# A change to a kernel

A Trainium2 kernel in raw Bass. Each change is traced through the code before it is run; then its result is given, and at the end why.

## The inputs

From the reference program:

~~~python
kernel_name = 'mk_xattn_ffn_d1_seqx_r2_36c7b2'
~~~

The reference program's inputs, by name, type and shape:

~~~text
x: float32 [32, 100, 512]
ctx_1024: float32 [32, 722, 512]
L0_xattn_WQ: float32 [512, 512]
L0_xattn_WK: float32 [512, 512]
L0_xattn_WV: float32 [512, 512]
L0_xattn_Wfc: float32 [512, 512]
L0_xattn_bfc: float32 [512]
L0_ffn_gate_w: float32 [16, 512]
L0_ffn_Wg: float32 [16, 1024, 512]
L0_ffn_Wu: float32 [16, 1024, 512]
L0_ffn_Wd: float32 [16, 512, 1024]
L0_ffn_Ws_g: float32 [1024, 512]
L0_ffn_Ws_u: float32 [1024, 512]
L0_ffn_Ws_d: float32 [512, 1024]
~~~

## The kernel

This version passes the check below. Parts that the changes do not touch are left out, as marked.

~~~python
from contextlib import ExitStack
import numpy as np
import concourse.bass as bass
from concourse import mybir
P = 128
B, SQ, D = 32, 100, 512
NH = 16
DK = D // NH
KC = D // P
HC = P // DK
TOK = B * SQ
GB = 4
GT = GB * SQ
NG = B // GB
E = 16
# ... lines 16 to 18 left out
SLOTS = B * CAP
# ... lines 20 to 32 left out
AX = mybir.AxisListType
ds = bass.ds
def ge(eng, sem, value):
    if not isinstance(value, int) or value > 0:
        eng.wait_ge(sem, value)
def ge_apart(eng, passed, sem, value):
    ge(eng, sem, value)
    if not isinstance(value, int):
        eng.sem_inc(passed, 1)
class Halves:
    def __init__(self, ctx, nc, name, shape):
        self.hi = ctx.enter_context(nc.sbuf_tensor(name + "_hi", shape, f32r))
        self.lo = ctx.enter_context(nc.sbuf_tensor(name + "_lo", shape, f32r))
def product(nc, out, lhs, rhs, li, ri, first, last):
    nc.tensor.matmul(out, lhs.hi[li], rhs.hi[ri], start=first, stop=False)
    nc.tensor.matmul(out, lhs.hi[li], rhs.lo[ri], start=False, stop=False)
    return nc.tensor.matmul(out, lhs.lo[li], rhs.hi[ri], start=False, stop=last)
def low_part(eng, lo, whole, hi):
    return eng.tensor_tensor(lo, whole, hi.bitcast(f32), ALU.subtract)
def attention(nc, t, logits):
    ctx = ExitStack()
    with ctx:
        def sb(name, shape, dt=f32):
            return ctx.enter_context(nc.sbuf_tensor(name, shape, dt))
        def sem(name):
            return ctx.enter_context(nc.semaphore(name))
        w = {m: Halves(ctx, nc, "w" + m, [P, KC, D]) for m in "kqvo"}
        xin = sb("xin", [SQ, GB, D])
        xn = sb("xn", [SQ, D])
        xT = Halves(ctx, nc, "xT", [P, KC, GT])
        craw = sb("craw", [P, KC, GT])
        cT = Halves(ctx, nc, "cT", [P, KC, GT])
        qT = Halves(ctx, nc, "qT", [P, KC, GT])
        kT = Halves(ctx, nc, "kT", [P, KC, GT])
        kbd = Halves(ctx, nc, "kbd", [P, KC, HC * SQ])
        v = [Halves(ctx, nc, f"v{i}", [SQ, D]) for i in range(2)]
        probs = sb("probs", [P, 2, NH * SQ])
        pT = Halves(ctx, nc, "pT", [SQ, KC, HC * SQ])
        yT = Halves(ctx, nc, "yT", [P, KC, SQ])
        xres = sb("xres", [SQ, D])
        x2 = sb("x2", [SQ, 2, D])
        xn2 = sb("xn2", [SQ, D])
        x2T = Halves(ctx, nc, "x2T", [P, KC, GT])
        gate = Halves(ctx, nc, "gate", [P, KC, E])
        gate_raw = sb("gate_raw", [P, KC, E])
        lgT = sb("lgT", [E, GT])
        ident = sb("ident", [P, P])
        own = sb("own", [P, HC])
        mask = sb("mask_sb", [SQ, SQ])
        bias = sb("bias_sb", [SQ, D])
        stats1 = sb("stats1", [SQ, 2, 6])
        stats2 = sb("stats2", [SQ, 2, 6])
        mv1 = sb("mv1", [SQ, 2, 2])
        mv2 = sb("mv2", [SQ, 2, 2])
        half = sb("half", [SQ, 1])
        peak = sb("peak", [SQ, 2, NH])
        total = sb("total", [SQ, 2, NH])
        A = ctx.enter_context(nc.psum_tensor("psA", [P, KC, 512], f32))
        Bk = [ctx.enter_context(nc.psum_tensor(f"psB{i}", [P, 512], f32)) for i in range(2)]
        C = ctx.enter_context(nc.psum_tensor("psC", [P, 512], f32))
        Dk = ctx.enter_context(nc.psum_tensor("psD", [P, 512], f32))
# ... lines 94 to 96 left out
        w_hi, w_lo = sem("w_hi"), sem("w_lo")
        gate_hi, gate_lo = sem("gate_hi"), sem("gate_lo")
        setup = sem("setup")
        x_in = [sem(f"x_in{i}") for i in range(GB)]
        ctx_in = sem("ctx_in")
        xres_in = sem("xres_in")
        ln1_stats, ln1_mv, ln1_eps, ln1_rstd, xn_done = (sem(s) for s in
            ("ln1_stats", "ln1_mv", "ln1_eps", "ln1_rstd", "xn_done"))
        xt_full, xT_hi, xT_lo = sem("xt_full"), sem("xT_hi_s"), sem("xT_lo_s")
        ctx_hi, ctx_lo = sem("ctx_hi"), sem("ctx_lo")
# ... lines 107 to 114 stand in the diff
            ("ln2_stats", "ln2_mv", "ln2_eps", "ln2_rstd", "xn2_done"))
        x2t_full, x2T_hi, x2T_lo = sem("x2t_full"), sem("x2T_hi_s"), sem("x2T_lo_s")
        LG_full, lgT_done, LGt_full, lg_done = (sem(s) for s in
            ("LG_full", "lgT_done", "LGt_full", "lg_done"))
        x2_out = [sem(f"x2_out{i}") for i in range(2)]
        xn2_out = sem("xn2_out")
        x2T_out = sem("x2T_out")
        WS = 2 * len("kqvo")
        def stage(j):
            return probs[:, j % 2, 0:2 * D].rearrange("p (k n) -> p k n", k=2)
        def part(m, j):
# ... lines 126 to 137 stand in the diff
            with eng.Fori(1, NG - 2) as g:
                for b in range(GB):
                    step(g, b)
            for g in (NG - 2, NG - 1):
                for b in range(GB):
                    step(g, b)
            for b in range(3):
                step(NG, b)
        dve_passed, pool_passed, pe_passed = sem("dve_passed"), sem("pool_passed"), sem("pe_passed")
        block = ctx.enter_context(nc.Block())
        @block.sync
        def _(sp):
            def load_x(m, slot):
                sp.dma_start(xin[:, slot, :], t.x[ds(m * SQ, SQ), :]).then_inc(x_in[slot], 16)
# ... lines 152 to 154 left out
            def load_ctx(g):
                sp.dma_start(craw[:, :, :], t.ctxT.rearrange("(k p) n -> p k n", p=P)
                             [:, :, ds(g * GT, GT)]).then_inc(ctx_in, 16)
# ... lines 158 to 162 left out
            for m in range(2, GB):
                load_x(m, m)
            for j in range(2, WS):
                ge(sp, w_lo, j - 1)
                load_w(j)
                if j == 3:
                    sp.wait_ge(xn_done, 1)
                    load_x(4, 0)
            sp.dma_start(mask[:, :], t.mask).then_inc(consts_in, 16)
            sp.dma_start(bias[:, :], t.bfc.partition_broadcast(SQ)).then_inc(consts_in, 16)
            sp.dma_start(gate_raw[:, :, :], t.gateT.rearrange("(k p) n -> p k n", p=P)).then_inc(gate_in, 16)
            sp.wait_ge(ctx_lo, GB)
            load_ctx(1)
            for m in range(5, 8):
                sp.wait_ge(xn_done, m - 3)
                load_x(m, m % GB)
            def step(g, b):
                n = g * GB + b
                if has(n + 8) and not (isinstance(g, int) and g >= NG - 2):
                    ge(sp, xn_done, n + 5)
                    load_x(n + 8, b)
                if has(n - 2):
                    sp.wait_ge(x2_done, n - 1)
                    sp.dma_start(t.x2[ds((n - 2) * SQ, SQ), :], x2[:, b % 2, :]).then_inc(x2_out[b % 2], 16)
                    sp.wait_ge(xn2_done, n - 1)
                    sp.dma_start(t.xn2[ds((n - 2) * SQ, SQ), :], xn2[:, :]).then_inc(xn2_out, 16)
                if has(n - 1):
                    ge(sp, x2_done, n - 1)
                    sp.dma_start(xres[:, :], t.x[ds((n - 1) * SQ, SQ), :]).then_inc(xres_in, 16)
                if b == 2 and has(n - 6):
                    sp.wait_ge(x2T_lo, n - 2)
                    for side, dst in ((x2T.hi, t.x2T_hi), (x2T.lo, t.x2T_lo)):
                        sp.dma_start(dst[:, :, ds((g - 1) * GT, GT)], side[:, :, :].bitcast(f32)).then_inc(x2T_out, 16)
                if b == 3 and not (isinstance(g, int) and g >= NG - 2):
                    sp.wait_ge(ctx_lo, n + 5)
# ... lines 198 to 202 left out
            sp.wait_ge(x2T_out, 32 * NG)
        @block.gpsimd
        def _(pool):
            pool.memset(ident[:, :], 0.0).then_inc(setup, 1)
            pool.memset(half[:, :], -0.5).then_inc(setup, 1)
            pool.wait_ge(setup, 2)
            pool.affine_select(out=ident[:, :], in_=ident[:, :], compare_op=ALU.not_equal, fill=1.0,
                               base=0, pattern=[[-1, P]], channel_multiplier=1).then_inc(setup, 1)
            def rstd(mv, slot, stat, eps_done, done, count):
                ge_apart(pool, pool_passed, stat, count)
                var = mv[:, slot, 1:2]
                pool.tensor_scalar(var, var, EPS, None, ALU.add).then_inc(eps_done, 1)
                pool.wait_ge(eps_done, count)
                pool.tensor_tensor(var, var, half[:, :], ALU.pow).then_inc(done, 1)
            def ctx_split(m, b):
# ... lines 218 to 226 stand in the diff
                                   .broadcast_to([P, KC, HC, SQ]),
                                   own[:, :].unsqueeze(1).unsqueeze(3).broadcast_to([P, KC, HC, SQ]),
                                   ALU.mult).then_inc(kbd_lo, 1)
            rstd(mv1, 0, ln1_mv, ln1_eps, ln1_rstd, 1)
            pool.memset(kbd.hi[:, :, :].bitcast(f32), 0.0).then_inc(setup, 1)
            pool.memset(own[:, :], 0.0).then_inc(setup, 1)
            pool.wait_ge(setup, 5)
            pool.affine_select(out=own[:, :], in_=own[:, :], compare_op=ALU.is_ge, fill=1.0, base=-DK,
                               pattern=[[-DK, HC]], channel_multiplier=1).then_inc(setup, 1)
            pool.wait_ge(setup, 6)
            pool.affine_select(out=own[:, :], in_=own[:, :], compare_op=ALU.is_ge, fill=0.0, base=0,
                               pattern=[[-DK, HC]], channel_multiplier=1).then_inc(setup, 1)
            for b in range(GB):
# ... lines 240 to 272 stand in the diff
            def copy(out, in_):
                return nc.scalar.activation(out, in_, ACT.Copy)
            def w_split(j):
                act.wait_ge(w_in[j % 2], 16 * (j // 2 + 1))
                copy(part(w["kqvo"[j // 2]].hi, j), stage(j)).then_inc(w_hi, 1)
            def xT_split(m, b):
                act.wait_ge(xt_full, m + 1)
                copy(xT.hi[:, :, b * SQ:(b + 1) * SQ], C[:, 0:KC * SQ].rearrange("p (k n) -> p k n", k=KC))\
                    .then_inc(xT_hi, 1)
            def ctx_split(m, b, g):
                if b == 0:
                    act.wait_ge(ctx_in, 16 * (g + 1))
                s = slice(b * SQ, (b + 1) * SQ)
                copy(cT.hi[:, :, s], craw[:, :, s]).then_inc(ctx_hi, 1)
            def kbd_split(n, b):
                for j in range(HC):
                    q = slice(DK * j, DK * (j + 1))
                    last = copy(kbd.hi[q, :, j * SQ:(j + 1) * SQ], kT.hi[q, :, b * SQ:(b + 1) * SQ].bitcast(f32))
                last.then_inc(kbd_hi, 1)
            for j in range(2):
                w_split(j)
            for b in range(GB):
                ctx_split(b, b, 0)
                xT_split(b, b)
                if b < 3:
                    w_split(2 * b + 2)
                    w_split(2 * b + 3)
# ... lines 300 to 348 stand in the diff
                    for j in range(HC):
# ... lines 350 to 355 stand in the diff
            def w_split(j):
                dve.wait_ge(w_hi, j + 1)
                low_part(nc.vector, part(w["kqvo"[j // 2]].lo, j), stage(j), part(w["kqvo"[j // 2]].hi, j)).then_inc(w_lo, 1)
            def ln1_first(m, slot, g_loads):
                dve.wait_ge(x_in[slot], 16 * g_loads)
                nc.vector.bn_stats(stats1[:, 0, :], xin[:, slot, :]).then_inc(ln1_stats, 1)
                ge(dve, xn_done, m - 1)
                ge_apart(dve, dve_passed, ln1_stats, m + 1)
                nc.vector.bn_aggr(mv1[:, slot % 2, :], stats1[:, 0, :]).then_inc(ln1_mv, 1)
            def ln1_second(m, slot):
                dve.wait_ge(ln1_rstd, m + 1)
                ge(dve, xt_full, m)
                nc.vector.tensor_scalar(xn[:, :], xin[:, slot, :], mv1[:, slot % 2, 0:1],
                                        mv1[:, slot % 2, 1:2], ALU.subtract, ALU.mult).then_inc(xn_done, 1)
            def xT_split(m, b):
                dve.wait_ge(xT_hi, m + 1)
                s = slice(b * SQ, (b + 1) * SQ)
                low_part(nc.vector, xT.lo[:, :, s], C[:, 0:KC * SQ].rearrange("p (k n) -> p k n", k=KC),
                         xT.hi[:, :, s]).then_inc(xT_lo, 1)
            ln1_first(0, 0, 1)
            ln1_second(0, 0)
            for b in range(GB):
                w_split(2 * b)
                ln1_first(b + 1, (b + 1) % GB, 1 + (b + 1) // GB)
                w_split(2 * b + 1)
                xT_split(b, b)
                ln1_second(b + 1, (b + 1) % GB)
# ... lines 383 to 419 stand in the diff
                    stored = g * 2 + b // 2 - 1
                    ge(dve, x2_out[b % 2], 16 * stored)
                    nc.vector.tensor_tensor(x2[:, b % 2, :], Dk[0:SQ, :], xres[:, :], ALU.add).then_inc(x2_done, 1)
                    dve.wait_ge(x2_done, n - 1)
# ... lines 424 to 457 stand in the diff
            def turn(src, dst_full):
                for k in range(KC):
                    last = nc.tensor.transpose(C[:, k * SQ:(k + 1) * SQ], src[:, k * P:(k + 1) * P], ident[0:SQ, 0:SQ])
                last.then_inc(dst_full, 1)
            pe.wait_ge(setup, 3)
            for b in range(GB):
# ... lines 464 to 526 stand in the diff
                    pe.wait_ge(y_lo, n - 1)
                    if has(n):
                        pe.wait_ge(v_lo, n + 1)
                    else:
                        pe.wait_ge(x2_done, n - 2)
                    for c in range(KC):
# ... lines 533 to 570 stand in the diff
    with ctx:
        def sb(name, shape, dt=f32):
            return ctx.enter_context(nc.sbuf_tensor(name, shape, dt))
        def sem(name):
            return ctx.enter_context(nc.semaphore(name))
        RG, RD = 4, 4
        gu_raw = sb("gu_raw", [P, RG, 2 * KC * P])
        dn_raw = sb("dn_raw", [P, RD, D])
        gu = Halves(ctx, nc, "gu", [P, FC, 2 * KC * P])
        dn = Halves(ctx, nc, "dn", [P, FC, D])
        xT = [Halves(ctx, nc, "xT0", [P, KC, N0]), Halves(ctx, nc, "xT1", [P, KC, SLOTS])]
# ... lines 582 to 585 left out
        ident = sb("ident2", [P, P])
        prob = sb("prob", [SQ, B, E])
# ... lines 588 to 595 left out
        idx = sb("idx", [P, XT_N * E], u32)
        wgt = sb("wgt", [P, XT_N * E])
# ... lines 598 to 601 left out
        Y = [ctx.enter_context(nc.psum_tensor(f"psY{i}", [P, 512], f32)) for i in range(4)]
        X = Y[3]
# ... lines 604 to 611 left out
        summed = sem("summed2")
# ... lines 613 to 616 left out
        xt_full, x_hi, x_lo = sem("xt_full2"), sem("x_hi"), sem("x_lo")
# ... lines 618 to 644 left out
        dve_passed, pool_passed, pe_passed = sem("dve_passed"), sem("pool_passed"), sem("pe_passed")
        block = ctx.enter_context(nc.Block())
        @block.sync
        def _(sp):
# ... lines 649 to 656 left out
            def load_tokens(p, par):
                n, _ = spec(p)
                ge(sp, gu_full, FC * (p - 1))
                for dst, src in ((xT[par].hi, t.x2T_hi), (xT[par].lo, t.x2T_lo)):
                    sp.dma_start(dst[:, :, 0:n].bitcast(f32), src[:, :, ds(shared_row(p), n)]).then_inc(xt_in[par], 16)
# ... lines 662 to 677 left out
        def _(pool):
            pool.dma_start(row_base[:, :], t.row_base).then_inc(row_base_in, 16)
            pool.memset(ident[:, :], 0.0).then_inc(ident_done, 1)
# ... lines 681 to 683 left out
            def shared(p, par):
                for i in range(spec(p)[1]):
                    ge_apart(pool, pool_passed, base_out[i], 16 * p)
                    pool.dma_start(out_tile[:, i, :], t.x2[ds(shared_row(p) + i * P, P), :]).then_inc(base_in[i], 16)
# ... lines 688 to 703 left out
                for i in range(spec(p)[1]):
                    ge_apart(pool, pool_passed, summed, tiles_before(p) + i + 1)
                    pool.dma_start(t.out[ds(shared_row(p) + i * P, P), :], out_tile[:, i, :]).then_inc(base_out[i], 16)
# ... lines 707 to 711 left out
            def gather(e):
                for i in range(XT_N):
                    ge_apart(pool, pool_passed, gathered[i], 16 * e)
                pool.tensor_copy(idx_gather[:, :].unsqueeze(2), of_expert(idx, e)).then_inc(idx_gather_set, 1)
# ... lines 716 to 721 left out
            def expert(e, par):
# ... lines 723 to 727 left out
                pool.tensor_copy(idx_scatter[:, :].unsqueeze(2), of_expert(idx, e)).then_inc(idx_scatter_set, 1)
                ge_apart(pool, pool_passed, idx_scatter_set, e + 1)
                for i in range(XT_N):
                    ge_apart(pool, pool_passed, eo_done, XT_N * e + i + 1)
                    pool.indirect_dma_start(t.out, bass.IndirectOffsetOnAxis(ap=idx_scatter[:, i:i + 1], axis=0),
                                            out_tile[:, i, :], None, compute_op=ALU.add).then_inc(scattered, 16)
            passes(pool, shared, expert)
            pool.wait_ge(scattered, 16 * XT_N * E)
# ... lines 736 to 739 left out
        def _(pe):
# ... lines 741 to 765 left out
            def outputs_read(pe, p):
                if isinstance(p, int) and p == 0:
                    return
                if p_is_expert[0]:
                    e = p - SH
                    if isinstance(e, int) and e == 0:
                        pe.wait_ge(summed, tiles_before(SH))
# ... lines 773 to 815 left out
        def _(act):
            def copy(out, in_):
                return nc.scalar.activation(out, in_, ACT.Copy)
# ... lines 819 to 956 left out
def build(nc, t):
    nc_ctx = ExitStack()
    with nc_ctx:
        logits = nc_ctx.enter_context(nc.sbuf_tensor("logits", [SQ, B * E], f32))
        attention(nc, t, logits)
        feed_forward(nc, t, logits)
def kernel(x, ctx_1024, L0_xattn_WQ, L0_xattn_WK, L0_xattn_WV, L0_xattn_Wfc, L0_xattn_bfc, L0_ffn_gate_w,
# ... lines 964 to 992 left out
    t.wgu, t.wdn, t.mask, t.row_base = ap["wgu"], ap["wdn"], ap["mask"], ap["row_base"]
    t.out = nc.dram_tensor("out", (TOK, D), f32, kind="ExternalOutput").ap()
    t.x2 = nc.dram_tensor("after_attention", (TOK, D), f32, kind="Internal").ap()
    t.xn2 = nc.dram_tensor("after_attention_normed", (TOK, D), f32, kind="Internal").ap()
    t.x2T_hi = nc.dram_tensor("normed_turned_hi", (P, KC, TOK), f32, kind="Internal").ap()
    t.x2T_lo = nc.dram_tensor("normed_turned_lo", (P, KC, TOK), f32, kind="Internal").ap()
# ... lines 999 to 1003 left out
~~~

## The check

Each version is built for the chip and then run in the instruction-level simulator with its race detector on. The run must end, and the outputs must be finite and agree with the reference within bounds. A version can fail by a data race, a semaphore race, a deadlock, NaN or inf, wrong values, a read of memory that it has not written, or a refusal by the build. The simulator fills memory that was never written with NaN and refuses most reads of bytes that still belong to an earlier tile. The race detector takes semaphore waits and drains, with what follows from them, as order. Queue order serves between TensorE's matmuls and transposes, except in the row-tile case below; on another engine it does not order a compute instruction's write after an earlier compute instruction's read, whatever the distance. It also counts as data races, when nothing orders them, two engines on one PSUM bank and 32-partition quadrant, reads included; two matmuls from different row tiles of one tiling mode into one bank and quadrant; and two Pool instructions in which different Q7 cores both read or both write the same 16 partitions, the cores being counted from each operand's start partition. A wait on an engine's compute instruction covers its earlier compute instructions. Most reads of SBUF or PSUM bytes last written under another tensor's name are refused, padding included.

## Change 1, to the kernel above

~~~diff
--- before.py
+++ after.py
@@ -107,8 +107,8 @@
         B_full, B_act, B_dve = sem("B_full"), sem("B_act"), sem("B_dve")
         kbd_hi, kbd_lo = sem("kbd_hi_s"), sem("kbd_lo_s")
         V_full, v_hi, v_lo = sem("V_full"), sem("v_hi"), sem("v_lo")
-        S_full, masked, peaked, shifted, exped, summed, inverted, normed = (sem(s) for s in
-            ("S_full", "masked", "peaked", "shifted", "exped", "summed", "inverted", "normed"))
+        S_full, masked, peaked, shift_done, exped, inverted, normed = (sem(s) for s in
+            ("S_full", "masked", "peaked", "shift_done", "exped", "inverted", "normed"))
         PV_full, y_hi, y_lo = sem("PV_full"), sem("y_hi"), sem("y_lo")
         O_full, biased, x2_done = sem("O_full"), sem("biased"), sem("x2_done")
         ln2_stats, ln2_mv, ln2_eps, ln2_rstd, xn2_done = (sem(s) for s in
@@ -126,12 +126,17 @@
             return m[:, 2 * (j % 2):2 * (j % 2) + 2, :]
         def has(n):
             return not isinstance(n, int) or 0 <= n < B
-        def kq_groups(g):
-            return min(g + 1, NG) if isinstance(g, int) else g + 1
+        def has_next(g, b):
+            return b == GB - 1 and not (isinstance(g, int) and g >= NG - 1)
+        def uses_before(g, b):
+            return 2 * KC * (min(g + 1, NG) if isinstance(g, int) else g + 1) + KC * (GB * g + b - 1)
+        def uses_p(g, b, c):
+            return uses_before(g, b) + (c + 2 if c >= 2 and has_next(g, b) else c) + 1
         def uses_kq(g, i):
-            return 8 * g + (4 * (4 * g - 1) if not isinstance(g, int) or g else 0) + i + 1
-        def uses_p(g, b, c):
-            return 8 * kq_groups(g) + 4 * (4 * g + b - 1) + c + 1
+            return uses_before(g, GB - 1) + (2, 3, 6, 7, 8, 9, 10, 11)[i] + 1
+        def uses_kq_of(g, i):
+            return i + 1 if isinstance(g, int) and g == 0 else uses_kq(g - 1, i)
+        HH = NH // 2
         def groups(eng, step):
             for b in range(GB):
                 step(0, b)
@@ -218,9 +223,7 @@
                 pool.wait_ge(ctx_hi, m + 1)
                 s = slice(b * SQ, (b + 1) * SQ)
                 low_part(nc.gpsimd, cT.lo[:, :, s], craw[:, :, s], cT.hi[:, :, s]).then_inc(ctx_lo, 1)
-            def kbd_split(g_of, n, b):
-                if b == 0:
-                    pool.wait_ge(B_dve, uses_kq(g_of, KC - 1))
+            def kbd_split(n, b):
                 ge(pool, S_full, n)
                 pool.tensor_tensor(kbd.lo[:, :, :].rearrange("p c (j k) -> p c j k", j=HC),
                                    kT.lo[:, :, b * SQ:(b + 1) * SQ].bitcast(f32).unsqueeze(2)
@@ -240,33 +243,37 @@
                 rstd(mv1, (b + 1) % 2, ln1_mv, ln1_eps, ln1_rstd, b + 2)
                 ctx_split(b, b)
             pool.wait_ge(setup, 7)
+            pool.wait_ge(B_dve, KC)
+            kbd_split(0, 0)
+            def normalise(n, b, half):
+                heads = slice(half * HH, (half + 1) * HH)
+                scores = probs[0:SQ, b % 2, :].rearrange("p (h k) -> p h k", h=NH)[:, heads, :]
+                pool.wait_ge(inverted, 2 * n + half + 1)
+                pool.tensor_tensor(scores, scores, total[:, b % 2, heads].unsqueeze(2).broadcast_to([SQ, HH, SQ]),
+                                   ALU.mult).then_inc(normed, 1)
             def step(g, b):
                 n = g * GB + b
-                if has(n) and b == 0:
-                    kbd_split(g, n, b)
                 if has(n + 4):
                     ctx_split(n + 4, b)
+                if has(n) and b < GB - 1:
+                    kbd_split(n + 1, b + 1)
                 if has(n - 2):
                     if isinstance(g, int) and g == 0 and b == 2:
                         pool.wait_ge(consts_in, 32)
                     pool.wait_ge(xres_in, 16 * (n - 1))
                     xr = xres[:, :]
                     pool.tensor_tensor(xr, xr, bias[:, :], ALU.add).then_inc(biased, 1)
-                scores = probs[0:SQ, b % 2, :].rearrange("p (h k) -> p h k", h=NH)
-                if has(n):
-                    pool.wait_ge(peaked, n + 1)
-                    pool.tensor_tensor(scores, scores, peak[:, b % 2, :].unsqueeze(2).broadcast_to([SQ, NH, SQ]),
-                                       ALU.subtract).then_inc(shifted, 1)
-                if has(n) and b < GB - 1:
-                    kbd_split(g, n + 1, b + 1)
-                if has(n + 5):
-                    rstd(mv1, (b + 1) % 2, ln1_mv, ln1_eps, ln1_rstd, n + 6)
+                if has_next(g, b):
+                    pool.wait_ge(B_dve, uses_kq(g, KC - 1))
+                    kbd_split(n + 1, 0)
                 if has(n - 2):
                     rstd(mv2, b % 2, ln2_mv, ln2_eps, ln2_rstd, n - 1)
                 if has(n):
-                    pool.wait_ge(inverted, n + 1)
-                    pool.tensor_tensor(scores, scores, total[:, b % 2, :].unsqueeze(2).broadcast_to([SQ, NH, SQ]),
-                                       ALU.mult).then_inc(normed, 1)
+                    normalise(n, b, 0)
+                if has(n + 5):
+                    rstd(mv1, (b + 1) % 2, ln1_mv, ln1_eps, ln1_rstd, n + 6)
+                if has(n):
+                    normalise(n, b, 1)
             groups(pool, step)
         @block.scalar
         def _(act):
@@ -300,49 +307,76 @@
             act.wait_ge(gate_in, 16)
             copy(gate.hi[:, :, :], gate_raw[:, :, :]).then_inc(gate_hi, 1)
             act.wait_ge(setup, 5)
+            def kq_hi(i, use):
+                act.wait_ge(B_full, use)
+                copy((kT if i < KC else qT).hi[:, i % KC, :], Bk[i % 2][:, 0:GT]).then_inc(B_act, 1)
+            def v_split(b, n):
+                act.wait_ge(V_full, n + 1)
+                ge(act, PV_full, n - 1)
+                copy(v[b % 2].hi[:, :], Dk[0:SQ, :]).then_inc(v_hi, 1)
+            for i in range(2 * KC):
+                kq_hi(i, i + 1)
+                if i == KC - 1:
+                    act.wait_ge(B_act, KC)
+                    kbd_split(0, 0)
+            v_split(0, 0)
+            def exponentials(n, b, c):
+                if c % 2 == 0:
+                    act.wait_ge(shift_done, 2 * n + c // 2 + 1)
+                for h in range(c * HC, (c + 1) * HC):
+                    scores = probs[0:SQ, b % 2, h * SQ:(h + 1) * SQ]
+                    last = nc.scalar.activation(scores, scores, ACT.Exp, bias=peak[:, b % 2, h:h + 1], scale=DK ** -0.5,
+                                                accum_out=total[:, b % 2, h:h + 1])
+                if c % 2:
+                    last.then_inc(exped, 1)
+            def p_hi(g, b, c):
+                act.wait_ge(B_full, uses_p(g, b, c))
+                copy(pT.hi[:, c, :], Bk[c % 2][0:SQ, 0:HC * SQ]).then_inc(B_act, 1)
+            def x2T_split(g, b, n):
+                act.wait_ge(x2t_full, n - 2)
+                o = (b + 1) % GB
+                if o == 0 and not (isinstance(g, int) and g == 0):
+                    ge(act, x2T_out, 32 * g)
+                copy(x2T.hi[:, :, o * SQ:(o + 1) * SQ],
+                     C[:, 0:KC * SQ].rearrange("p (k n) -> p k n", k=KC)).then_inc(x2T_hi, 1)
+            def logits_turned_in(g):
+                act.wait_ge(LG_full, g)
+                copy(lgT[:, :], C[0:E, 0:GT]).then_inc(lgT_done, 1)
+            def logits_out(g):
+                act.wait_ge(LGt_full, g)
+                copy(logits[:, ds((g - 1) * GB * E, GB * E)], C[0:SQ, 0:GB * E]).then_inc(lg_done, 1)
             def step(g, b):
                 n = g * GB + b
-                if has(n) and b == 0:
-                    for i in range(KC):
-                        act.wait_ge(B_full, uses_kq(g, i))
-                        copy(kT.hi[:, i, :], Bk[i % 2][:, 0:GT]).then_inc(B_act, 1)
-                    act.wait_ge(B_act, uses_kq(g, KC - 1))
-                    ge(act, S_full, n)
-                    kbd_split(n, b)
-                    for i in range(KC):
-                        act.wait_ge(B_full, uses_kq(g, KC + i))
-                        copy(qT.hi[:, i, :], Bk[i % 2][:, 0:GT]).then_inc(B_act, 1)
-                if has(n):
-                    act.wait_ge(V_full, n + 1)
-                    ge(act, PV_full, n - 1)
-                    copy(v[b % 2].hi[:, :], Dk[0:SQ, :]).then_inc(v_hi, 1)
                 if has(n + 4):
-                    xT_split(n + 4, b)
                     ctx_split(n + 4, b, g + 1)
-                if has(n - 1):
-                    ge(act, PV_full, n - 1)
-                    for c in range(KC):
-                        act.wait_ge(B_full, uses_p(g, b, c))
-                        copy(pT.hi[:, c, :], Bk[c % 2][0:SQ, 0:HC * SQ]).then_inc(B_act, 1)
                 if has(n) and b < GB - 1:
                     act.wait_ge(S_full, n + 1)
                     kbd_split(n + 1, b + 1)
+                if has(n - 1):
+                    ge(act, PV_full, n - 1)
+                    for c in (0, 1):
+                        p_hi(g, b, c)
+                if has(n - 7) and b == 3:
+                    logits_turned_in(g)
                 if has(n):
-                    act.wait_ge(shifted, n + 1)
-                    scores = probs[0:SQ, b % 2, :]
-                    nc.scalar.activation(scores, scores, ACT.Exp, scale=DK ** -0.5).then_inc(exped, 1)
-                if has(n - 3):
-                    act.wait_ge(x2t_full, n - 2)
-                    o = (b + 1) % GB
-                    if o == 0 and not (isinstance(g, int) and g == 0):
-                        ge(act, x2T_out, 32 * g)
-                    copy(x2T.hi[:, :, o * SQ:(o + 1) * SQ],
-                         C[:, 0:KC * SQ].rearrange("p (k n) -> p k n", k=KC)).then_inc(x2T_hi, 1)
-                if has(n - 6) and b == 2:
-                    act.wait_ge(LG_full, g)
-                    copy(lgT[:, :], C[0:E, 0:GT]).then_inc(lgT_done, 1)
-                    act.wait_ge(LGt_full, g)
-                    copy(logits[:, ds((g - 1) * GB * E, GB * E)], C[0:SQ, 0:GB * E]).then_inc(lg_done, 1)
+                    exponentials(n, b, 0)
+                if has_next(g, b):
+                    for i in (0, 1):
+                        kq_hi(i, uses_kq(g, i))
+                if has(n - 7) and b == 3:
+                    logits_out(g)
+                if has(n - 1):
+                    for c in (2, 3):
+                        p_hi(g, b, c)
+                if has_next(g, b):
+                    for i in (2, 3):
+                        kq_hi(i, uses_kq(g, i))
+                    act.wait_ge(B_act, uses_kq(g, KC - 1))
+                    kbd_split(n + 1, 0)
+                if has(n):
+                    exponentials(n, b, 1)
+                if has(n + 4):
+                    xT_split(n + 4, b)
                 if has(n - 1):
                     act.wait_ge(PV_full, n)
                     ge(act, O_full, n - 1)
@@ -350,6 +384,25 @@
                         q = slice(DK * j, DK * (j + 1))
                         last = copy(yT.hi[q, :, :], A[q, :, j * SQ:(j + 1) * SQ])
                     last.then_inc(y_hi, 1)
+                if has_next(g, b):
+                    for i in (4, 5):
+                        kq_hi(i, uses_kq(g, i))
+                if has(n - 3) and b == 3:
+                    x2T_split(g, b, n)
+                if has(n):
+                    exponentials(n, b, 2)
+                if has(n + 1):
+                    v_split(b + 1, n + 1)
+                if has_next(g, b):
+                    for i in (6, 7):
+                        kq_hi(i, uses_kq(g, i))
+                if has(n - 3) and b < 3:
+                    x2T_split(g, b, n)
+                if has(n):
+                    exponentials(n, b, 3)
+                if isinstance(g, int) and g == NG and b == 2:
+                    logits_turned_in(g)
+                    logits_out(g)
             groups(act, step)
         @block.vector
         def _(dve):
@@ -383,37 +436,65 @@
             dve.wait_ge(gate_hi, 1)
             low_part(nc.vector, gate.lo[:, :, :], gate_raw[:, :, :], gate.hi[:, :, :]).then_inc(gate_lo, 1)
             dve.wait_ge(consts_in, 32)
+            def kq_lo(i, use):
+                side = kT if i < KC else qT
+                dve.wait_ge(B_act, use)
+                low_part(nc.vector, side.lo[:, i % KC, :], Bk[i % 2][:, 0:GT], side.hi[:, i % KC, :]).then_inc(B_dve, 1)
+            def v_split(b, n):
+                dve.wait_ge(v_hi, n + 1)
+                low_part(nc.vector, v[b % 2].lo[:, :], Dk[0:SQ, :], v[b % 2].hi[:, :]).then_inc(v_lo, 1)
+            for i in range(2 * KC):
+                kq_lo(i, i + 1)
+            v_split(0, 0)
+            def peaks(g, n, b, half):
+                heads = slice(half * HH, (half + 1) * HH)
+                chunks = slice(half * KC // 2, (half + 1) * KC // 2)
+                scores = probs[0:SQ, b % 2, :].rearrange("p (h k) -> p h k", h=NH)[:, heads, :]
+                top = peak[:, b % 2, heads]
+                if half == 0:
+                    dve.wait_ge(S_full, n + 1)
+                    if not (isinstance(g, int) and g == 0 and b < 2):
+                        dve.wait_ge(B_full, uses_p(g, b - 1, 3) if b else uses_p(g - 1, 3, 3))
+                nc.vector.tensor_tensor(
+                    scores.rearrange("p (c j) k -> p c j k", j=HC),
+                    A[0:SQ, chunks, 0:HC * SQ].rearrange("p c (j k) -> p c j k", j=HC),
+                    mask[:, :].unsqueeze(1).unsqueeze(1).broadcast_to([SQ, KC // 2, HC, SQ]),
+                    ALU.add).then_inc(masked, 1)
+                dve.wait_ge(masked, 2 * n + half + 1)
+                nc.vector.tensor_reduce(top, scores, AX.X, ALU.max).then_inc(peaked, 1)
+                dve.wait_ge(peaked, 2 * n + half + 1)
+                nc.vector.tensor_scalar(top, top, -DK ** -0.5, None, ALU.mult).then_inc(shift_done, 1)
+            def invert(n, b, half):
+                heads = slice(half * HH, (half + 1) * HH)
+                dve.wait_ge(exped, 2 * n + half + 1)
+                nc.vector.reciprocal(total[:, b % 2, heads], total[:, b % 2, heads]).then_inc(inverted, 1)
+            def p_lo(g, b, c):
+                dve.wait_ge(B_act, uses_p(g, b, c))
+                low_part(nc.vector, pT.lo[:, c, :], Bk[c % 2][0:SQ, 0:HC * SQ], pT.hi[:, c, :]).then_inc(B_dve, 1)
+            def x2T_split(b, n):
+                dve.wait_ge(x2T_hi, n - 2)
+                o = (b + 1) % GB
+                low_part(nc.vector, x2T.lo[:, :, o * SQ:(o + 1) * SQ],
+                         C[:, 0:KC * SQ].rearrange("p (k n) -> p k n", k=KC),
+                         x2T.hi[:, :, o * SQ:(o + 1) * SQ]).then_inc(x2T_lo, 1)
             def step(g, b):
                 n = g * GB + b
-                bank = Bk
-                if has(n) and b == 0:
-                    for i in range(2 * KC):
-                        dve.wait_ge(B_act, uses_kq(g, i))
-                        side = kT if i < KC else qT
-                        low_part(nc.vector, side.lo[:, i % KC, :], bank[i % 2][:, 0:GT], side.hi[:, i % KC, :])\
-                            .then_inc(B_dve, 1)
                 if has(n):
-                    dve.wait_ge(v_hi, n + 1)
-                    low_part(nc.vector, v[b % 2].lo[:, :], Dk[0:SQ, :], v[b % 2].hi[:, :]).then_inc(v_lo, 1)
-                scores = probs[0:SQ, b % 2, :].rearrange("p (h k) -> p h k", h=NH)
+                    peaks(g, n, b, 0)
+                if has(n - 1):
+                    for c in (0, 1):
+                        p_lo(g, b, c)
                 if has(n):
-                    dve.wait_ge(S_full, n + 1)
-                    if not (isinstance(g, int) and g == 0 and b < 2):
-                        m_g, m_b = (g, b - 1) if b else (g - 1, 3)
-                        dve.wait_ge(B_full, uses_p(m_g, m_b, 3))
-                    nc.vector.tensor_tensor(
-                        scores.rearrange("p (c j) k -> p c j k", c=KC),
-                        A[0:SQ, :, 0:HC * SQ].rearrange("p c (j k) -> p c j k", j=HC),
-                        mask[:, :].unsqueeze(1).unsqueeze(1).broadcast_to([SQ, KC, HC, SQ]),
-                        ALU.add).then_inc(masked, 1)
-                    dve.wait_ge(masked, n + 1)
-                    nc.vector.tensor_reduce(peak[:, b % 2, :], scores, AX.X, ALU.max).then_inc(peaked, 1)
-                if has(n + 4):
-                    xT_split(n + 4, b)
+                    peaks(g, n, b, 1)
+                if has_next(g, b):
+                    for i in (0, 1):
+                        kq_lo(i, uses_kq(g, i))
                 if has(n - 1):
-                    for c in range(KC):
-                        dve.wait_ge(B_act, uses_p(g, b, c))
-                        low_part(nc.vector, pT.lo[:, c, :], bank[c % 2][0:SQ, 0:HC * SQ], pT.hi[:, c, :]).then_inc(B_dve, 1)
+                    for c in (2, 3):
+                        p_lo(g, b, c)
+                if has_next(g, b):
+                    for i in (2, 3):
+                        kq_lo(i, uses_kq(g, i))
                 if has(n - 2):
                     dve.wait_ge(O_full, n - 1)
                     dve.wait_ge(biased, n - 1)
@@ -424,34 +505,40 @@
                     nc.vector.bn_stats(stats2[:, 0, :], x2[:, b % 2, :]).then_inc(ln2_stats, 1)
                     ge_apart(dve, dve_passed, ln2_stats, n - 1)
                     nc.vector.bn_aggr(mv2[:, b % 2, :], stats2[:, 0, :]).then_inc(ln2_mv, 1)
+                if has(n):
+                    invert(n, b, 0)
+                if has(n + 4):
+                    xT_split(n + 4, b)
                 if has(n + 5):
-                    o = (b + 1) % GB
-                    ln1_first(n + 5, o, g + 2 + (b + 1) // GB)
-                if has(n - 3):
-                    dve.wait_ge(x2T_hi, n - 2)
-                    o = (b + 1) % GB
-                    low_part(nc.vector, x2T.lo[:, :, o * SQ:(o + 1) * SQ],
-                             C[:, 0:KC * SQ].rearrange("p (k n) -> p k n", k=KC),
-                             x2T.hi[:, :, o * SQ:(o + 1) * SQ]).then_inc(x2T_lo, 1)
-                if has(n):
-                    dve.wait_ge(exped, n + 1)
-                    nc.vector.tensor_reduce(total[:, b % 2, :], scores, AX.X, ALU.add).then_inc(summed, 1)
-                    dve.wait_ge(summed, n + 1)
-                    nc.vector.reciprocal(total[:, b % 2, :], total[:, b % 2, :]).then_inc(inverted, 1)
+                    ln1_first(n + 5, (b + 1) % GB, g + 2 + (b + 1) // GB)
+                if has(n - 1):
+                    dve.wait_ge(y_hi, n)
+                    for j in range(HC):
+                        q = slice(DK * j, DK * (j + 1))
+                        last = low_part(nc.vector, yT.lo[q, :, :], A[q, :, j * SQ:(j + 1) * SQ], yT.hi[q, :, :])
+                    last.then_inc(y_lo, 1)
+                if has_next(g, b):
+                    for i in (4, 5):
+                        kq_lo(i, uses_kq(g, i))
                 if has(n + 5):
                     ln1_second(n + 5, (b + 1) % GB)
+                if has(n - 3) and b == 3:
+                    x2T_split(b, n)
+                if has(n + 1):
+                    v_split(b + 1, n + 1)
+                if has_next(g, b):
+                    for i in (6, 7):
+                        kq_lo(i, uses_kq(g, i))
                 if has(n - 2):
                     dve.wait_ge(ln2_rstd, n - 1)
                     ge(dve, x2t_full, n - 2)
                     ge(dve, xn2_out, 16 * (n - 2))
                     nc.vector.tensor_scalar(xn2[:, :], x2[:, b % 2, :], mv2[:, b % 2, 0:1],
                                             mv2[:, b % 2, 1:2], ALU.subtract, ALU.mult).then_inc(xn2_done, 1)
-                if has(n - 1):
-                    dve.wait_ge(y_hi, n)
-                    for j in range(HC):
-                        q = slice(DK * j, DK * (j + 1))
-                        last = low_part(nc.vector, yT.lo[q, :, :], A[q, :, j * SQ:(j + 1) * SQ], yT.hi[q, :, :])
-                    last.then_inc(y_lo, 1)
+                if has(n - 3) and b < 3:
+                    x2T_split(b, n)
+                if has(n):
+                    invert(n, b, 1)
             groups(dve, step)
         @block.tensor
         def _(pe):
@@ -464,63 +551,86 @@
                 pe.wait_ge(xn_done, b + 1)
                 ge(pe, xT_lo, b)
                 turn(xn, xt_full)
+            def kq(i, use):
+                if not isinstance(use, int) or use > 2:
+                    pe.wait_ge(B_dve, use - 2)
+                weights, moving = (w["k"], cT) if i < KC else (w["q"], xT)
+                for k in range(KC):
+                    last = product(nc, Bk[i % 2][:, 0:GT], weights, moving,
+                                   (slice(None), k, slice((i % KC) * P, (i % KC + 1) * P)),
+                                   (slice(None), k, slice(None)), k == 0, k == KC - 1)
+                last.then_inc(B_full, 1)
+            def values(b):
+                tokens = slice(b % GB * SQ, (b % GB + 1) * SQ)
+                for k in range(KC):
+                    last = product(nc, Dk[0:SQ, :], cT, w["v"], (slice(None), k, tokens),
+                                   (slice(None), k, slice(None)), k == 0, k == KC - 1)
+                last.then_inc(V_full, 1)
+            pe.wait_ge(ctx_lo, GB)
+            pe.wait_ge(w_lo, 2)
+            for i in range(KC):
+                kq(i, i + 1)
+            pe.wait_ge(xT_lo, GB)
+            pe.wait_ge(w_lo, 4)
+            for i in range(KC, 2 * KC):
+                kq(i, i + 1)
+            pe.wait_ge(w_lo, 6)
+            values(0)
+            def p_turn(g, b, n, c):
+                if c % 2 == 0:
+                    pe.wait_ge(normed, 2 * (n - 1) + c // 2 + 1)
+                pe.wait_ge(B_dve, uses_p(g, b, c) - 2)
+                for j in range(HC):
+                    h = c * HC + j
+                    last = nc.tensor.transpose(Bk[c % 2][0:SQ, j * SQ:(j + 1) * SQ],
+                                               probs[0:SQ, (b + 1) % 2, h * SQ:(h + 1) * SQ], ident[0:SQ, 0:SQ])
+                last.then_inc(B_full, 1)
+            def x2_turn(g, b, n):
+                pe.wait_ge(xn2_done, n - 2)
+                if has(n + 4):
+                    pe.wait_ge(xT_lo, n + 5)
+                else:
+                    ge(pe, x2T_lo, n - 3)
+                    ge(pe, lg_done, g if b == 3 else g - 1)
+                turn(xn2, x2t_full)
+            def router(g, n):
+                pe.wait_ge(x2T_lo, GB * g)
+                if not isinstance(g, int) or g == 1:
+                    pe.wait_ge(gate_lo, 1)
+                for k in range(KC):
+                    last = product(nc, C[0:E, 0:GT], gate, x2T, (slice(None), k, slice(None)),
+                                   (slice(None), k, slice(None)), k == 0, k == KC - 1)
+                last.then_inc(LG_full, 1)
+            def router_turn(g):
+                ge_apart(pe, pe_passed, lgT_done, g)
+                for i in range(GB):
+                    last = nc.tensor.transpose(C[0:SQ, i * E:(i + 1) * E], lgT[:, i * SQ:(i + 1) * SQ],
+                                               ident[0:E, 0:E])
+                last.then_inc(LGt_full, 1)
             def step(g, b):
                 n = g * GB + b
                 first_group = isinstance(g, int) and g == 0
-                tokens = slice(b * SQ, (b + 1) * SQ)
-                if has(n) and b == 0:
-                    pe.wait_ge(ctx_lo, n + 4)
-                    if first_group:
-                        pe.wait_ge(w_lo, 2)
-                    for i in range(2 * KC):
-                        if i == KC:
-                            pe.wait_ge(xT_lo, n + 4)
-                            if first_group:
-                                pe.wait_ge(w_lo, 4)
-                        if i >= 2 or not first_group:
-                            pe.wait_ge(B_dve, uses_kq(g, i - 2))
-                        weights, moving = (w["k"], cT) if i < KC else (w["q"], xT)
-                        for k in range(KC):
-                            last = product(nc, Bk[i % 2][:, 0:GT], weights, moving,
-                                           (slice(None), k, slice((i % KC) * P, (i % KC + 1) * P)),
-                                           (slice(None), k, slice(None)), k == 0, k == KC - 1)
-                        last.then_inc(B_full, 1)
-                if has(n):
-                    if first_group and b == 0:
-                        pe.wait_ge(w_lo, 6)
-                    ge(pe, x2_done, n - 2)
-                    if first_group and b in (1, 2):
-                        pe.wait_ge(v_lo, n)
-                    for k in range(KC):
-                        last = product(nc, Dk[0:SQ, :], cT, w["v"], (slice(None), k, tokens),
-                                       (slice(None), k, slice(None)), k == 0, k == KC - 1)
-                    last.then_inc(V_full, 1)
                 if has(n):
                     pe.wait_ge(kbd_hi, n + 1)
                     pe.wait_ge(kbd_lo, n + 1)
                     if b == 0:
-                        pe.wait_ge(B_dve, uses_kq(g, 2 * KC - 1))
+                        pe.wait_ge(B_dve, uses_kq_of(g, 2 * KC - 1))
                     ge(pe, y_lo, n - 1)
                     for c in range(KC):
-                        last = product(nc, A[0:SQ, c, 0:HC * SQ], qT, kbd, (slice(None), c, tokens),
+                        last = product(nc, A[0:SQ, c, 0:HC * SQ], qT, kbd, (slice(None), c, slice(b * SQ, (b + 1) * SQ)),
                                        (slice(None), c, slice(None)), True, True)
                     last.then_inc(S_full, 1)
-                if has(n + 4):
-                    pe.wait_ge(xn_done, n + 5)
-                    ge(pe, x2T_lo, n - 3)
-                    if b == 3:
-                        ge(pe, lg_done, g)
-                    turn(xn, xt_full)
                 if has(n - 1):
-                    pe.wait_ge(normed, n)
-                    for c in range(KC):
-                        pe.wait_ge(B_dve, uses_p(g, b, c - 2))
-                        for j in range(HC):
-                            h = c * HC + j
-                            last = nc.tensor.transpose(Bk[c % 2][0:SQ, j * SQ:(j + 1) * SQ],
-                                                       probs[0:SQ, (b + 1) % 2, h * SQ:(h + 1) * SQ],
-                                                       ident[0:SQ, 0:SQ])
-                        last.then_inc(B_full, 1)
+                    for c in (0, 1):
+                        p_turn(g, b, n, c)
+                if has(n - 7) and b == 3:
+                    router(g, n)
+                if has_next(g, b):
+                    pe.wait_ge(ctx_lo, n + 5)
+                    for i in (0, 1):
+                        kq(i, uses_kq(g, i))
+                if has(n - 7) and b == 3:
+                    router_turn(g)
                 if has(n - 2):
                     if first_group and b == 2:
                         pe.wait_ge(w_lo, 8)
@@ -533,38 +643,48 @@
                         last = product(nc, Dk[0:SQ, :], yT, w["o"], (slice(None), c, slice(None)),
                                        (slice(None), c, slice(None)), c == 0, c == KC - 1)
                     last.then_inc(O_full, 1)
-                if has(n - 3):
-                    pe.wait_ge(xn2_done, n - 2)
-                    if has(n + 4):
-                        pe.wait_ge(xT_lo, n + 5)
-                    else:
-                        ge(pe, x2T_lo, n - 3)
-                        ge(pe, lg_done, g if b == 3 else g - 1)
-                    turn(xn2, x2t_full)
-                if has(n - 6) and b == 2:
-                    pe.wait_ge(x2T_lo, n - 2)
-                    if not isinstance(g, int) or g == 1:
-                        pe.wait_ge(gate_lo, 1)
-                    for k in range(KC):
-                        last = product(nc, C[0:E, 0:GT], gate, x2T, (slice(None), k, slice(None)),
-                                       (slice(None), k, slice(None)), k == 0, k == KC - 1)
-                    last.then_inc(LG_full, 1)
-                    ge_apart(pe, pe_passed, lgT_done, g)
-                    for i in range(GB):
-                        last = nc.tensor.transpose(C[0:SQ, i * E:(i + 1) * E], lgT[:, i * SQ:(i + 1) * SQ],
-                                                   ident[0:E, 0:E])
-                    last.then_inc(LGt_full, 1)
                 if has(n - 1):
-                    pe.wait_ge(B_dve, uses_p(g, b, KC - 1))
+                    for c in (2, 3):
+                        p_turn(g, b, n, c)
+                if has_next(g, b):
+                    for i in (2, 3):
+                        kq(i, uses_kq(g, i))
+                if has(n + 4):
+                    pe.wait_ge(xn_done, n + 5)
+                    ge(pe, x2T_lo, n - 3)
+                    if b == 3:
+                        ge(pe, lg_done, g)
+                    turn(xn, xt_full)
+                if has(n - 1):
                     if has(n):
-                        pe.wait_ge(masked, n + 1)
+                        pe.wait_ge(masked, 2 * n + 2)
                     else:
                         pe.wait_ge(y_lo, n - 1)
                     for c in range(KC):
+                        pe.wait_ge(B_dve, uses_p(g, b, c))
                         last = product(nc, A[:, c, 0:HC * SQ], v[(b + 1) % 2], pT,
                                        (slice(None), slice(c * P, (c + 1) * P)),
                                        (slice(None), c, slice(None)), True, True)
                     last.then_inc(PV_full, 1)
+                if has_next(g, b):
+                    pe.wait_ge(xT_lo, n + 5)
+                    for i in (4, 5):
+                        kq(i, uses_kq(g, i))
+                if has(n - 3) and b == 3:
+                    x2_turn(g, b, n)
+                if has(n + 1):
+                    ge(pe, x2_done, n - 1)
+                    if first_group and b < 2:
+                        pe.wait_ge(v_lo, n + 1)
+                    values(b + 1)
+                if has_next(g, b):
+                    for i in (6, 7):
+                        kq(i, uses_kq(g, i))
+                if has(n - 3) and b < 3:
+                    x2_turn(g, b, n)
+                if isinstance(g, int) and g == NG and b == 2:
+                    router(g, n)
+                    router_turn(g)
             groups(pe, step)
 def feed_forward(nc, t, logits):
     ctx = ExitStack()
~~~

### Trace

1. Hunks in order.
 - Semaphores: `shifted` and `summed` go; `shift_done` arrives.
 - Counters: `kq_groups` goes; `uses_before`, `uses_p`, `uses_kq`, `uses_kq_of`, `has_next` number the uses of the two `Bk` banks.
 - Pool: `kbd_split` loses its B_dve wait; the subtract is dropped; `normalise` runs per half (8 heads) on `probs` and `total`.
 - ACT: group 0's K/Q and v(0) go to a prologue; the next group's K/Q run inside step (g,3); v runs one step ahead; Exp runs per head with `bias=peak` and `accum_out=total`; the router's copies move to b=3.
 - DVE: `peaks` in halves (A banks 0-1, then 2-3), `invert` in halves, K/Q and v low parts moved.
 - PE: same moves; router at (g,3), or at the end of (8,2); PV waits per chunk.

2. Counter. P=128, DK=32, HC=4, KC=4, HH=8. uses_before(g,b)=8·min(g+1, NG)+4(4g+b-1), with NG=8. PE in step (g,3) issues p0,p1,kq0,kq1,p2,p3,kq2..kq7, offsets 0..11. `uses_kq` maps i to 2,3,6,7,8..11; `uses_p` gives 0,1,4,5. Step 1: 8+0, so p0..p3 are uses 9..12. Step 3: uses 17..28; step 4: uses_before=16+12=28, p0 is 29. Step 32: 64+124=188, uses 189..192, the true total 64+128. ACT and DVE issue their copies in that same sequence. Parity follows i%2 and c%2, so `use-2` is always the same bank: counts hold.

3. Do K/Q of g+1 overwrite live data at (g,3)? kT.lo's last reader is Pool's `kbd_split(n)` at step n-1. PE waits `kbd_lo, n+1` before S(n), which precedes kq0; then B_full, ACT, B_act, DVE. kT.hi's last reader, ACT's own copy, is covered through `kbd_hi`. `kbd_split(n+1, 0)` on ACT has no explicit S_full wait, but its B_full wait on kq0 covers S(n) on PE; Pool has `ge(pool, S_full, n)`, here n+1. Pool's wait `uses_kq(g, KC-1)` covers kT.lo; the prologue uses `B_dve, KC`. Ordered.

4. Softmax chain. `peaks` at n waits S_full n+1 and the B_full of p3 in step n-1, which turned probs of n-2, the same parity. For n=2 this is use 12; for n=4, uses_p(0,3,3)=16+5+1=22, the p3 of step 3. That wait implies normed 2(n-2)+2, hence all earlier reads of `peak` and `total` in that slot.
 masked, peaked and shift_done are 2n+1, 2n+2; ACT waits 2n+c//2+1 at c=0 and 2. exped rises after c=1 and c=3; `invert` waits 2n+half+1; Pool the same on inverted; PE waits `normed, 2*(n-1)+c//2+1`. The arithmetic is exp(scale·s - scale·max), with `-DK ** -0.5` parsing as the negative scale. The Trainium skill gives an ACTIVATE a per-partition bias and an accumulator output summed along the free dimension; each head is one 100-element run written to its own `total` column.
 Whether one head's sum could leak into the next is a reset question the Trainium skill does not spell out; the operand is used in its plain form. `total` is written before `invert` reads it.

5. Does `probs` still hold weight staging when `peaks` first writes it? `w_split(6)` and `w_split(7)` on DVE read both slots. S(0) waits `uses_kq_of(0, 7)`=8 on B_dve, a DVE instruction after both, so S_full 1 carries the order back.

6. A banks. PE's PV(n-1) waits `masked, 2*n + 2`, both halves read. S(n+1) waits y_lo n, after ACT then DVE read A, with y_hi between. At n=32 PE waits y_lo 31; S(31) was already masked before PV(30). Closed.

7. v and Dk. values(n+1) in step n waits x2_done n-1, the add of O(n-2). For n=0,1, which have no O, `pe.wait_ge(v_lo, n + 1)` frees Dk. O(n-2) waits v_lo n+1, v(n) having been made in step n-1. v slot (b+1)%2 was read by PV(n-1); ACT's `ge(act, PV_full, n - 1)` called with n+1 waits for n. PV(0) has v_lo 1 from step 0; PV(31) has v_lo 32 from step 31.

8. cT. ACT writes slot b at the start of step n; the last reader values(n) ran in step n-1, and `v_split` waited V_full n+1 there; K of group g is earlier on PE. Pool's low half follows ctx_hi. K of g+1 waits ctx_lo n+5=4g+8. The xT slots of g+1 are written after Q of g, covered by xt_full; Q waits xT_lo n+5.

9. C bank. At (g,3) `router` waits x2T_lo 4g, the count the previous step's x2_turn reaches, and that turn is C's last user. LG, lgT_done g, LGt, lg_done g, then xT's turn waits lg_done g and x2T_lo n-3. x2_turn waits xT_lo n+5, or in the last groups x2T_lo and lg_done. In steps 1 to 3 no x2_turn lies between xT turns: is xT(n+3) read out? xn_done n+5 comes from `ln1_second` in step n-1, after `xT_split` on DVE, and a wait covers earlier instructions. Closed.
 x2T slot 0 is overwritten at (g,3) after the router: ACT waits x2t_full, later on PE than the router, and x2T_out 32g, issued by SP at (g,2). The final router at (8,2) waits x2T_lo 32 after its own step's split.

10. Deadlock walk at (g,3). DVE: peaks0, p0,p1, peaks1, kq0,1, p2,3, kq2,3, x2, invert0, xT, ln1_first, y, kq4,5, ln1_second, x2T, v, kq6,7, xn2, invert1. ACT: ctx, p0,1, LG copy, exp0, kq0,1, LGt copy, p2,3, kq2,3, kbd, exp1, xT, y, kq4,5, x2T, exp2, v, kq6,7, exp3. invert0 needs exp1, which needs nothing later on DVE. Pool's kbd(n+1,0) needs kq3, before x2; rstd mv2 needs x2; normalise0 needs invert0; rstd mv1 needs ln1_first; then ln1_second needs that. PE's p2,p3 need normed 2n from Pool's previous step. PE's kq4 needs xT_lo, whose ACT copy follows exp1. No edge points forward to a blocked item. SP at (g,2) blocks on x2T_lo 4g, but xres for step n comes from SP step n-1 and x for n+5 from step n-3, so nothing there needs it.

11. Same-engine reuse. mv1, stats1, stats2, xn and xn2 keep their waits: `ge(dve, xn_done, m - 1)`, ln1_rstd, ln2_rstd, `x2t_full, n-2`. pT is rewritten after PV_full n-1. yT after O_full n-1. lgT is rewritten after LG_full g, later on PE than the earlier LGt.

12. Legality. Views are 4-D at most: `[SQ, 2, 4, 100]`. Pool touches only SBUF, all operands starting at partition 0. The `half` argument shadows the tile only inside `normalise` and `peaks`; `rstd` still sees the tile. No printed attention line still uses `shifted` or `summed`, and no tile is added.

13. Weighing. No unordered access, cycle or miscount was found. The riskiest new access is the early overwrite of kT, kbd and qT at (g,3), closed by S(n) preceding kq0 on PE together with `act.wait_ge(B_full, use)`. What remains uncertain is the accumulator form of Exp. The forecast is a pass.

Verdict before the run: it passes the check (chance of passing: 85 in 100).

### Result

The version failed with a data race.

~~~text
PsumBankConflict: PSUM bank conflict (core 0): PE WRITE(psA) and the earlier DVE READ(psA) both use PSUM bank 0, partitions 0-31, and nothing orders them: the earlier instruction is DVE instruction #38 and engine PE is only synchronized with DVE instructions through #37.
Prior Instruction I-1762 : DVE TensorTensor wait:S[S_full]>=1 out=[dt.float32@probs_set:[[3200, 100], [1, 800]]] in=[dt.float32@psA_set:[[2048, 100], [512, 2], [1, 400]], dt.float32@mask_sb_set:[[100, 100], [0, 2], [0, 4], [1, 100]]] op=AluOpType.add  update:S[masked]++1
Current Instruction I-2982 :  PE Matmult wait:S[kbd_lo_s]>=2 out=[dt.float32@psA_set:[[2048, 100], [1, 400]]] in=[dt.float32r@kbd_hi_set:[[1600, 128], [1, 400]], dt.float32r@qT_hi_set+100:[[1600, 128], [1, 100]]] start_tensor_calc=True stop_tensor_calc=False tile_size=(128, 128) tile_position=(0, 0) 
~~~

## Trying a fix

PE's matmul of S(1), I-2982, writes bank 0 of psA while DVE's mask add of S(0), I-1762, may still read it. PE is ordered only through DVE #37; the add is #38. In the loop S(n) has `ge(pe, y_lo, n - 1)`, and y_lo n-1 follows PV(n-2), which waited for masked 2n-2. At n=1 that wait has count 0 and vanishes, and step 0 has no PV. Before, Pool waited `peaked, n + 1` ahead of `kbd_split(g, n + 1, b + 1)`, so kbd_lo 2 implied the read. Dropping the Pool subtract removed that wait. The repair must hold S(1) until both halves of `peaks` have read psA: masked 2. PE is the place, since Pool's early kbd_split can stay. From S(2) on, y_lo closes the order.

~~~diff
--- before.py
+++ after.py
@@ -616,4 +616,6 @@
                     if b == 0:
                         pe.wait_ge(B_dve, uses_kq_of(g, 2 * KC - 1))
+                    if first_group and b == 1:
+                        pe.wait_ge(masked, 2)
                     ge(pe, y_lo, n - 1)
                     for c in range(KC):
~~~

Both mask adds of step 0 increment masked to 2 after reading psA, so S(1) is ordered behind each bank it overwrites. They need only S_full 1 and DVE's earlier work, none of which needs S(1), so the new wait closes no cycle. Later steps have y_lo. No other first-step gap shows in the printed code. The remaining risk is a second fault hidden behind this stop, chiefly in the per-head accumulator or in left-out lines; it weighs less than the fit of this cause. Chance of passing: 82 in 100.

The patched version passed the check.

The run confirms that one wait at S(1) clears the race and that the check finds no second fault behind it; the patched version was not run on a chip. The patch cures the fault. The cause miscounts once: for S(n), PV(n-2) runs in step n-1, where `pe.wait_ge(masked, 2 * n + 2)` gives masked 2n, not 2n-2. It gives up S(1)'s first two chunks starting after masked 1; Pool, before `kbd_split(1, 1)`, is another place.

## Why change 1 failed

The rule is the check's: two engines on one PSUM bank and 32-partition quadrant need an order between them, reads included. The Trainium skill's PSUM page calls the overlap a hardware error with wrong reads, and overwriting the bank before the mask add has read it would spoil scores, so a run on a chip can give wrong results (not run).

For n of 2 or more, y_lo n-1 comes from DVE step n-1, after that step's `peaks`, in both versions.

The trace in hindsight. Step 6 went wrong. It closed the banks with "S(n+1) waits y_lo n" and tested only n=32 at the far end. The first trip, n=0, was never put in: the wait becomes `ge(pe, y_lo, 0)`, and the helper's `value > 0` test removes it.

Step 1 listed "the subtract is dropped" without the wait that left with it, `pool.wait_ge(peaked, n + 1)`, and no later step asked what that wait had ordered.

Step 7 did handle its own first trips, finding `pe.wait_ge(v_lo, n + 1)` for Dk; the same test on A would have found the gap. Step 13's finding of no unordered access falls with step 6. The accumulating Exp it doubted stands unchanged in the patched version, which passes. Step 12 has a harmless slip: it says that the `half` argument shadows the tile only inside `normalise` and `peaks`, but `invert(n, b, half)` takes it too.

To carry over. When a change deletes or moves a wait on one engine, list which later signals of that engine carried it to others, and put the first trip's numbers into every remaining wait, since a helper such as `ge` drops those of value 0.
